# A change to a kernel

A Trainium2 kernel in Tile. Each change is traced through the code before it is run; then its result is given, and at the end why.

## The inputs

From the reference program:

~~~python
kernel_name = 'mk_xattn_ffn_d4_seqx_r8_cc85b9'
~~~

The reference program's inputs, by name, type and shape:

~~~text
x: float32 [32, 64, 128]
ctx_1024: float32 [32, 64, 128]
mask_Bx1xSxS2_ik0: int32 [32, 1, 64, 64]
L0_ffn_w1: float32 [512, 128]
L0_ffn_conv_w: float32 [512, 1, 3]
L0_ffn_conv_b: float32 [512]
L0_ffn_w2: float32 [128, 512]
L1_xattn_Wk: float32 [128, 128]
L1_xattn_Wq: float32 [128, 128]
L1_xattn_Wv: float32 [128, 128]
L1_xattn_Wu: float32 [128, 128]
L1_xattn_bu: float32 [128]
L1_ffn_Wg: float32 [128, 8]
L1_ffn_bg: float32 [8]
L1_ffn_W1: float32 [8, 128, 512]
L1_ffn_b1: float32 [8, 512]
L1_ffn_W2: float32 [8, 512, 128]
L1_ffn_b2: float32 [8, 128]
L2_xattn_Wq: float32 [16, 128, 8]
L2_xattn_Wk: float32 [16, 128, 8]
L2_xattn_Wv: float32 [16, 128, 8]
L2_xattn_Wo: float32 [128, 128]
L2_xattn_bo: float32 [128]
L2_ffn_phi: float32 [128, 64, 32]
L2_ffn_W: float32 [64, 128, 128]
L2_ffn_b: float32 [64, 128]
L3_xattn_Wq: float32 [128, 128]
L3_xattn_bq: float32 [128]
L3_xattn_Wk: float32 [128, 128]
L3_xattn_bk: float32 [128]
L3_xattn_Wv: float32 [128, 128]
L3_xattn_bv: float32 [128]
L3_xattn_Wo: float32 [128, 128]
L3_xattn_bo: float32 [128]
L3_ffn_proj_w: float32 [6, 128]
L3_ffn_anchors: float32 [6, 6]
L3_ffn_routing_temp: float32 []
L3_ffn_w1: float32 [6, 128, 64]
L3_ffn_w2: float32 [6, 64, 128]
~~~

## The kernel

This version passes the check below. Parts that the changes do not touch are left out, as marked.

~~~python
from contextlib import ExitStack
import concourse.bass as bass
import concourse.tile as tile
from concourse import mybir
from concourse._compat import with_exitstack
F32 = mybir.dt.float32
BF16 = mybir.dt.bfloat16
I32 = mybir.dt.int32
U32 = mybir.dt.uint32
AF = mybir.ActivationFunctionType
ALU = mybir.AluOpType
AX = mybir.AxisListType
P = 128
B, S, D = 32, 64, 128
NT = B * S // P
NG = 4
TG = NT // NG
# ... lines 18 to 24 left out
def _bc(ap, axis, n):
    u = ap.unsqueeze(axis)
    shape = list(u.shape)
    shape[axis] = n
    return u.to_broadcast(shape)
@with_exitstack
def tile_layers(ctx: ExitStack, tc: tile.TileContext, io, out):
    nc = tc.nc
    keep = ctx.enter_context(tc.tile_pool(name="keep", bufs=1, reuse_waits="tile"))
    small = ctx.enter_context(tc.tile_pool(name="small", bufs=4, reuse_waits="tile"))
# ... lines 35 to 37 left out
    pools = [
        ps_stack.enter_context(tc.tile_pool(name=n, bufs=k, space=bass.MemoryType.PSUM, reuse_waits="tile"))
# ... lines 40 to 47 left out
    def in_order(start, engine=mybir.EngineType.PE):
        ins = [i for i in nc.cur_bb.bb.instructions[start:] if i.engine == engine]
        for prev, i in zip(ins, ins[1:]):
            tc.add_manual_dep(
                i,
                prev.name,
                mybir.DependencyInfo(mybir.DependencyClass.NoSync, mybir.DependencyReason.DATA),
                reason="in order",
            )
    X = [keep.tile([P, TG, D], F32, name=f"X{g}") for g in range(NG)]
    x_rows = io["x"].rearrange("(g t p) d -> g p t d", t=TG, p=P)
# ... lines 59 to 62 left out
    nc.sync.dma_start(con, io["con"])
    nc.scalar.dma_start(X[2], x_rows[2])
    nc.sync.dma_start(X[3], x_rows[3])
    for g in range(NG):
        nc.sync.dma_start(ctxT[:, g * 512 : (g + 1) * 512], io["ctxT"][:, g * 512 : (g + 1) * 512])
# ... lines 68 to 74 left out
    def rsqrt(v, n, name):
        gi = small.tile([P, n], I32, tag="rs_i", name=f"{name}_i")
        nc.vector.tensor_scalar(gi, v.bitcast(I32), 1, None, ALU.logical_shift_right)
        gj = small.tile([P, n], I32, tag="rs_j", name=f"{name}_j")
        nc.vector.tensor_scalar(gj, gi, -1.0, float(0x5F3759DF), ALU.mult, ALU.add)
        y = gj.bitcast(F32)
        for k in range(3):
            t = small.tile([P, n], F32, tag="rs_t", name=f"{name}_t{k}")
            nc.vector.tensor_tensor(t, y, y, ALU.mult)
            u = small.tile([P, n], F32, tag="rs_u", name=f"{name}_u{k}")
            nc.vector.scalar_tensor_tensor(u, t, -0.5, v, ALU.mult, ALU.mult)
            z = small.tile([P, n], F32, tag="rs_y", name=f"{name}_y{k}")
# ... lines 87 to 89 left out
    def norm(g, name, scalar=False):
        st = small.tile([P, TG, 6], F32, tag="ln_s", name=f"{name}_s{g}")
        mv = small.tile([P, TG, 2], F32, tag="ln_m", name=f"{name}_m{g}")
# ... lines 93 to 96 left out
        v = small.tile([P, TG], F32, tag="ln_v", name=f"{name}_v{g}")
# ... lines 98 to 100 left out
        if scalar:
            shift = small.tile([P, TG], F32, tag="ln_b", name=f"{name}_b{g}")
            nc.vector.scalar_tensor_tensor(shift, mv[:, :, 0], -1.0, r, ALU.mult, ALU.mult)
            for t in range(TG):
                nc.scalar.activation(
                    xl[:, t, :], X[g][:, t, :], AF.Identity, bias=shift[:, t : t + 1], scale=r[:, t : t + 1]
                )
            return xl
        for t in range(TG):
            nc.vector.tensor_scalar(
                xl[:, t, :], X[g][:, t, :], mv[:, t, 0:1], r[:, t : t + 1], ALU.subtract, ALU.mult
            )
        return xl
    def transposed(tiles, name):
        ps = bank(f"{name}_T")
        for t, a in enumerate(tiles):
            nc.tensor.transpose(ps[:, t * P : (t + 1) * P], a, ident)
        return ps
    def norm_T(g, name, xl=None):
        if xl is None:
            xl = norm(g, name)
        ps = transposed([xl[:, t, :] for t in range(TG)], f"{name}{g}")
        xT = keep.tile([P, 512], F32, tag=f"xT{g}", name=f"{name}_xT{g}")
        nc.scalar.copy(xT, ps)
        return xl, xT
    def add_to(g, ps):
        nc.vector.tensor_tensor(
            X[g].rearrange("p t d -> p (t d)"), X[g].rearrange("p t d -> p (t d)"), ps, ALU.add
        )
    def row_to_partitions(ps, cols):
        for t in range(TG):
            nc.tensor.matmul(
                ps[:, t * P : (t + 1) * P],
                cols[:, t : t + 1].to_broadcast([P, P]),
                ident,
                start=True,
                stop=True,
            )
    f0_stack = ctx.enter_context(ExitStack())
    f0 = f0_stack.enter_context(tc.tile_pool(name="f0p", bufs=1, side="right", reuse_waits="tile"))
    l1_stack = ctx.enter_context(ExitStack())
    l1p = l1_stack.enter_context(tc.tile_pool(name="l1p", bufs=1, side="right", reuse_waits="tile"))
    kb1 = [l1p.tile([P, 8, 4, S], F32, name=f"kb1_{k}") for k in range(2)]
    vb1 = l1p.tile([P, B, 4, 2, 17], F32, name="vb1")
    k_dram = [dram.tile([P, 8, S], F32, name=f"k_dram{g}") for g in range(NG)]
    v_dram = [dram.tile([P, 8, S], F32, name=f"v_dram{g}") for g in range(NG)]
    q_dram = [dram.tile([P, 8, S], F32, name=f"q_dram{g}") for g in range(NG)]
    half1 = {}
    def l1_load(dst, src):
        for h in range(8):
            eng = nc.gpsimd if h % 2 else nc.sync
            eng.dma_start(
                dst(h, slice(h * 16, h * 16 + 16)), src.rearrange("(b k) h m -> h k b m", k=16)[h]
            )
# ... lines 155 to 162 stand in the diff
                ps[:, q * 256 : (q + 1) * 256], cq[:, q], wat[:, 1:3, :], start=True, stop=True
            )
        psv = ps.rearrange("p (q w h u) -> p w q h u", q=4, w=2, h=8)
        ks = pool.tile([P, 8, 4, 16], F32, tag="l1_ks", name=f"ks{g}", bufs=1)
        nc.scalar.copy(ks, psv[:, 0].rearrange("p q h u -> p h q u"))
        vs = pool.tile([P, 8, 16, 4], F32, tag="l1_vs", name=f"vs{g}", bufs=1)
        nc.scalar.copy(vs, psv[:, 1].rearrange("p q h u -> p h u q"))
        nc.sync.dma_start(k_dram[g], ks.rearrange("p h q u -> p h (q u)"))
        nc.sync.dma_start(v_dram[g], vs.rearrange("p h u q -> p h (u q)"))
        ps = transposed(
            [ks[:, 2 * a : 2 * a + 2].rearrange("p h q u -> p (h q u)") for a in range(4)], f"kv{g}"
        )
        psv = ps.rearrange("p (a b k) -> p a b k", a=4, b=8)
        for h in range(2):
            half = slice(h * 64, h * 64 + 64)
            nc.scalar.copy(
                vb1[half, g * 8 : g * 8 + 8, :, h, :16].rearrange("p b a k -> p a b k"), psv[half]
            )
    def l1_scores(p, qs):
        sc = banks2(f"s1_{p}")
        for t2 in range(2):
            for h in range(2):
                for b2 in range(2):
                    half = slice(h * 64, h * 64 + 64)
                    b = 4 * (p % 2) + 2 * t2 + b2
                    pe_at[0] = nc.tensor.matmul(
                        sc[b2 * 64 : b2 * 64 + 64, h * 512 + t2 * 256 : h * 512 + t2 * 256 + 256],
                        qs[half, b, :],
                        kb1[p // 2 % 2][half, b].rearrange("p h m -> p (h m)"),
                        start=True,
                        stop=True,
                    )
        return sc.rearrange("p (n m) -> p n m", m=S)
    def l1_turn(eT, e, h, name):
        ef = e.rearrange("p n m -> p (n m)")
        ps = transposed([ef[:, (4 * h + k) * P : (4 * h + k + 1) * P] for k in range(4)], name)
        nc.scalar.copy(eT[:, h].rearrange("p t a r -> p (t a r)"), ps)
    def l1_values(ps, i, eT):
        t2 = i % 2
        for hp in range(4):
            for b2 in range(2):
                nc.tensor.matmul(
                    ps[b2 * 64 : b2 * 64 + 64, t2 * 136 + hp * 34 : t2 * 136 + (hp + 1) * 34],
                    eT[:, hp // 2, t2, hp % 2, b2 * 64 : b2 * 64 + 64],
                    vb1[:, 2 * i + b2, hp].rearrange("p h k -> p (h k)"),
                    start=True,
                    stop=True,
                )
    def second_steps(pool):
        vt, sc_, e_, eT_, po_, o_ = {}, {}, {}, {}, {}, {}
        def load(g):
            vt[g] = pool.tile([P, 8, S], F32, tag="l1_vt", name=f"vt{g}")
            l1_load(lambda h, at: vt[g][at], v_dram[g])
            load_keys1(g)
        def scores(p):
            sc_[p] = l1_scores(p, vt[p // 2])
        def softmax(p):
            sv = sc_.pop(p)
            e = e_[p] = pool.tile([P, 16, S], F32, tag="l1_ve", name=f"ve{p}", bufs=2)
            mx = small.tile([P, 16], F32, tag="sm_x", name=f"vx{p}")
            nc.vector.tensor_reduce(mx, sv, AX.X, ALU.max)
            nc.scalar.copy(e, sv)
            nc.gpsimd.tensor_tensor(e, e, _bc(mx, 2, S), ALU.subtract)
            nc.scalar.activation(e, e, AF.Exp, scale=0.25)
        def turn(i):
            p, h = divmod(i, 2)
            if h == 0:
                eT_[p] = pool.tile([P, 2, 2, 2, P], F32, tag="l1_veT", name=f"veT{p}", bufs=1)
            l1_turn(eT_[p], e_[p], h, f"vt{p}_{h}")
        def values(i):
            p, t2 = divmod(i, 2)
# ... lines 234 to 249 stand in the diff
            nc.scalar.copy(oT, ps)
            ps = bank(f"vp{g}_o")
            for t in range(TG):
                nc.tensor.matmul(
                    ps[:, t * D : (t + 1) * D],
                    oT[:, t * P : (t + 1) * P],
                    wat[:, 3, :],
                    start=True,
                    stop=True,
                )
            a = half1[g] = keep.tile([P, TG, D], F32, tag=f"xT{g}", name=f"half1_{g}")
            nc.scalar.copy(a.rearrange("p t d -> p (t d)"), ps)
            nc.gpsimd.tensor_tensor(a, a, _bc(rows[:, R_BU : R_BU + D], 1, TG), ALU.add)
        def rest(p):
            for h in range(2):
# ... lines 265 to 273 stand in the diff
        at = 1 + 4 * (ly - 1)
        cT = ctxT[:, g * 512 : (g + 1) * 512]
        ps = bank(f"a{ly}k{g}")
        nc.tensor.matmul(ps, wat[:, at, :], cT, start=True, stop=True)
        ks = pool.tile([P, 512], F32, tag="ks16", name=f"a{ly}kT{g}")
        if ly == 2:
            nc.scalar.copy(ks, ps)
        else:
            nc.scalar.activation(ks, ps, AF.Identity, bias=vec[:, V_BK : V_BK + 1])
        nc.scalar.dma_start(kd[ly, g], ks)
        for q in range(2):
            ps = bank(f"a{ly}v{g}_{q}")
            for b in range(4):
                c = (4 * q + b) * S
                for h in range(2):
                    nc.tensor.matmul(
                        ps[h * 64 : h * 64 + 64, b * D : (b + 1) * D],
                        cT[:, c : c + S],
                        wat[:, at + 1, :],
                        start=True,
                        stop=True,
                    )
            psv = ps.rearrange("p (b a h k) -> p b a h k", b=4, a=8, h=2)
            for h in range(2):
                half = slice(h * 64, h * 64 + 64)
                nc.scalar.copy(vb[half, 4 * q : 4 * q + 4, :, h, :8], psv[half, :, :, h, :])
        nc.scalar.dma_start(vd[ly, g], vb.rearrange("p b a h k -> p (b a h k)"))
    identb = f0.tile([P, P], BF16, name="identb0")
    onesb = f0.tile([P, P], BF16, name="onesb")
    round_c = f0.tile([P, 1], F32, name="round_c")
    w1k = f0.tile([P, 3, 512], F32, name="w1k")
    cb3 = f0.tile([3, 512], BF16, name="cb3")
    w2q = f0.tile([P, 512], BF16, name="w2q")
    def mean_abs(name, pool):
        w = pool.tile([P, 512], F32, tag="w_f", name=f"{name}_f")
        nc.sync.dma_start(w, io[name])
        s = f0.tile([P, 1], F32, name=f"{name}_s")
        nc.vector.tensor_reduce(s, w, AX.X, ALU.add, apply_absolute_value=True)
        ps = bank(f"{name}_p")
        nc.tensor.matmul(ps[:, :1], ones, s, start=True, stop=True)
        return w, ps
    def quantised(name, w, ps, q):
        m = f0.tile([P, 1], F32, name=f"{name}_m")
        nc.vector.tensor_scalar(m, ps[:, :1], 1.0 / 65536, EPS_Q, ALU.mult, ALU.max)
        sc = f0.tile([P, 1], F32, name=f"{name}_sc")
        nc.vector.reciprocal(sc, m)
        step = f0.tile([P, 1], F32, name=f"{name}_st")
        nc.vector.reciprocal(step, sc)
        nc.vector.tensor_scalar(w, w, sc, ROUND, ALU.mult, ALU.add)
        nc.vector.tensor_scalar(w, w, -ROUND, 1.0, ALU.add, ALU.min)
        nc.vector.tensor_scalar(q if q is not None else w, w, -1.0, None, ALU.max)
        return w, step
    def conv0(pool, w1):
        cw = pool.tile([P, 3, 512], F32, tag="cw", name="cw", bufs=1)
        nc.sync.dma_start(
# ... lines 329 to 334 stand in the diff
            part = pool.tile([1, 512], BF16, name=f"cb_{k}", bufs=1)
            nc.scalar.copy(part, cb)
            nc.scalar.dma_start(cb3[k : k + 1, :], part)
            if k < 2:
                nc.gpsimd.tensor_tensor(cb, cb, part, ALU.subtract)
    def scales(am, name):
        m = small.tile([P, TG], F32, tag="q_m", name=f"{name}_m")
        nc.vector.tensor_scalar(m, am, EPS_Q, None, ALU.max)
        rc = small.tile([P, TG], F32, tag="q_r", name=f"{name}_r")
        nc.vector.reciprocal(rc, m)
        s = small.tile([P, TG], F32, tag="q_s", name=f"{name}_s")
        nc.vector.tensor_scalar(s, rc, 127.0, None, ALU.mult)
        inv = small.tile([P, TG], F32, tag="q_i", name=f"{name}_i")
        nc.vector.reciprocal(inv, s)
        return s, inv
    def token_scales(g):
        xl = norm(g, "n1")
        am = small.tile([P, TG], F32, tag="q_a", name=f"am{g}")
        nc.vector.tensor_reduce(am, xl, AX.X, ALU.max, apply_absolute_value=True)
        s1, inv1 = scales(am, f"q1_{g}")
        st1 = small.tile([P, TG], F32, tag="q_w", name=f"st1_{g}")
        nc.vector.tensor_scalar(st1, inv1, step1, None, ALU.mult)
        return xl, s1, st1
    with tc.tile_pool(name="dtw", bufs=1, reuse_waits="tile") as dp:
        db_stack = ExitStack()
        db = db_stack.enter_context(tc.tile_pool(name="dtwb", bufs=2, reuse_waits="tile"))
        cx = dp.tile([P, NT, D], F32, name="cx")
        c_rows = io["ctx"].rearrange("(g t p) d -> g p t d", t=TG, p=P)
        for g in range(NG):
            nc.sync.dma_start(cx[:, g * TG : (g + 1) * TG, :], c_rows[g])
        cost = dp.tile([B, S + 1, S + 1], F32, name="cost")
        nc.gpsimd.memset(cost[:, 0, :], BIG)
        nc.gpsimd.memset(cost[:, :, 0:1], BIG)
        nc.gpsimd.memset(cost[:, 0, 0:1], 0.0)
        rw = dp.tile([P, 16, S], F32, name="rw")
        nc.sync.dma_start(rw.rearrange("p i j -> p (i j)"), io["rw"].to_broadcast([P, 16 * S]))
        pblk = dp.tile([P, NT, P], F32, name="pblk")
        nc.gpsimd.memset(pblk, 0.0)
        nc.sync.dma_start(wat, io["wat"].rearrange("p (w e) -> p w e", e=D))
        nc.sync.dma_start(rows, io["rows"].to_broadcast([P, R_END]))
        nc.sync.dma_start(vec, io["vec"])
        nc.gpsimd.memset(onesb, 1.0)
        nc.gpsimd.memset(round_c, ROUND)
        nc.scalar.activation(round_c, round_c, AF.Sqrt)
        nc.gpsimd.memset(round_c, ROUND)
        dist = dp.tile([B, S, S], F32, tag="bij", name="dist")
        d_dram = dram.tile([B, S, S], F32, name="d_dram")
        d2ps = [bank(f"d2_{h}") for h in range(2)]
        for g in range(NG):
            h, q = divmod(g, 2)
            psv = d2ps[h].rearrange("p (t j) -> p t j", j=S)
            xl = norm(g, "n0", scalar=True)
            pt = transposed([xl[:, t, :] for t in range(TG)], f"n0{g}")
            xm = db.tile([P, 512], F32, tag="xm", name=f"xm{g}")
            nc.scalar.activation(xm, pt, AF.Copy, scale=-2.0)
            xsq = db.tile([P, 512], F32, tag="xsq", name=f"xsq{g}")
            nc.scalar.activation(xsq, pt, AF.Square)
            csq = db.tile([P, 512], F32, tag="csq", name=f"csq{g}")
            nc.scalar.activation(csq, ctxT[:, g * 512 : (g + 1) * 512], AF.Square)
            for r in range(2):
                nc.tensor.matmul(
                    psv[r * 64 : r * 64 + 64, q * TG : (q + 1) * TG, :],
                    ones[:, :64],
                    xsq.rearrange("p (t r j) -> p t r j", r=2, j=S)[:, :, r, :],
                    start=True,
                    stop=False,
                )
            for b in range(8):
                r, t = b % 2, b // 2
                at = (g * 8 + b) * S
                dst = psv[r * 64 : r * 64 + 64, q * TG + t, :]
                nc.tensor.matmul(
                    dst, ctxT[:, at : at + S], xm[:, b * S : (b + 1) * S], start=False, stop=False
                )
                nc.tensor.matmul(
                    dst, csq[:, b * S : (b + 1) * S], ones[:, :S], start=False, stop=b >= 6
                )
        start = len(nc.cur_bb.bb.instructions)
        for h in range(2):
            ps = d2ps[h]
            d2 = db.tile([P, 512], F32, tag="d2", name=f"d2s{h}")
            nc.vector.tensor_scalar(d2, ps, 0.0, None, ALU.max)
            sq = db.tile([P, 512], F32, tag="sq", name=f"sq{h}")
            nc.scalar.activation(sq, d2, AF.Sqrt)
            gi = db.tile([P, 512], I32, tag="gi", name=f"gi{h}")
            nc.vector.tensor_scalar(gi, d2.bitcast(I32), 1, None, ALU.logical_shift_right)
            nc.vector.tensor_scalar(gi, gi, -1.0, float(0x5F3759DF), ALU.mult, ALU.add)
            er = db.tile([P, 512], F32, tag="er", name=f"er{h}")
            nc.scalar.activation(er, sq, AF.Square)
            nc.vector.tensor_tensor(er, er, d2, ALU.subtract)
            nc.vector.tensor_tensor(er, er, gi.bitcast(F32), ALU.mult)
            nc.vector.scalar_tensor_tensor(sq, er, -0.5, sq, ALU.mult, ALU.add)
            for r in range(2):
                nc.sync.dma_start(
                    d_dram[16 * h : 16 * h + 16].rearrange("(t r) i j -> r i t j", r=2)[r],
                    sq[r * 64 : r * 64 + 64, :].rearrange("p (t j) -> p t j", j=S),
                )
# ... lines 432 to 442 stand in the diff
            nc.gpsimd.memset(kb, 0.0)
# ... lines 444 to 454 stand in the diff
        part = dp.tile([P, 17, S + 1], F32, name="part")
        for i in range(S):
            up = small.tile([B, S], F32, tag="dtw_m", name=f"up{i}")
            nc.vector.tensor_tensor(up, cost[:, i, 1:], cost[:, i, :S], ALU.min)
            nc.vector.tensor_tensor_scan(
                cost[:, i + 1, 1:], up, dist[:, i, :], BIG, ALU.min, ALU.add
            )
# ... lines 462 to 469 stand in the diff
        nc.vector.tensor_tensor(stp, cd, cu, ALU.min)
        nc.vector.tensor_tensor(stp, stp, cl, ALU.is_le)
        go = dp.tile([P, 16, S], F32, tag="tb", name="go")
        nc.vector.tensor_tensor(go, cd, cu, ALU.is_le)
        nc.vector.scalar_tensor_tensor(go, go, -0.75, rw, ALU.mult, ALU.add)
        nc.vector.tensor_tensor(go, go, stp, ALU.mult)
        gof = go.rearrange("p i j -> p (i j)")
        stf = stp.rearrange("p i j -> p (i j)")
        nc.vector.tensor_tensor_scan(stf, gof, gof, 0.0, ALU.max, ALU.max)
        nc.gpsimd.memset(go[:, :, 0:1], 0.0)
        nc.vector.tensor_tensor(go[:, :, 1:], stp[:, :, 1:], stp[:, :, : S - 1], ALU.subtract)
# ... lines 481 to 491 stand in the diff
        for i in range(S - 1, 0, -1):
            junk = small.tile([B, S], F32, tag="dtw_m", name=f"jk{i}")
            nc.vector.scalar_tensor_tensor(
# ... lines 495 to 503 stand in the diff
                nc.tensor.matmul(
                    ps[r * 64 : r * 64 + 64, k * NT : (k + 1) * NT],
                    at[:, k : k + S],
                    ident[:B, r:B:2],
# ... lines 508 to 513 stand in the diff
        pb = dp.tile([P, NT, S], F32, tag="tc", name="pb")
        al = {}
        for g in range(NG + 1):
            if g < NG:
                gt = slice(g * TG, (g + 1) * TG)
                io_b = _bc(iota, 1, TG)
                nc.vector.tensor_tensor(pa[:, gt], io_b, _bc(lohi[:, 0, gt], 2, S), ALU.is_ge)
                nc.vector.tensor_tensor(pb[:, gt], io_b, _bc(lohi[:, 1, gt], 2, S), ALU.is_le)
                for r in range(2):
                    half = slice(r * 64, r * 64 + 64)
                    eng = nc.gpsimd if r else nc.vector
                    eng.tensor_tensor(pblk[half, gt, half], pa[half, gt], pb[half, gt], ALU.mult)
                al[g] = bank(f"al{g}")
                for t in range(TG):
                    k = g * TG + t
                    nc.tensor.matmul(
                        al[g][:, t * D : (t + 1) * D], pblk[:, k, :], cx[:, k, :], start=True, stop=True
                    )
            if g:
                add_to(g - 1, al[g - 1])
            if g == 1:
# ... lines 535 to 544 stand in the diff
            nc.gpsimd.memset(vb16[h * 64 : h * 64 + 64, :, :, h, 8:], 1.0)
        for ly in (2, 3):
            for g in range(NG):
                keys16(ly, g, db, vb16)
        db_stack.close()
    aw = l1_stack.enter_context(tc.tile_pool(name="a1w", bufs=2, side="right", reuse_waits="tile"))
    wf = ctx.enter_context(tc.tile_pool(name="wf", bufs=1, reuse_waits="tile"))
    phi = wf.tile([P, 2048], F32, name="phi")
    bsm = wf.tile([64, D], F32, name="bsm")
    nc.gpsimd.dma_start(phi, io["phi"])
    nc.gpsimd.dma_start(bsm, io["b"])
    def project_steps(g, o, w, name, bias=None):
        oT = work.tile([P, 512], F32, tag="oT", name=f"{name}_oT")
        def turn():
            ps = transposed([o[:, t, :] for t in range(TG)], name)
            if bias is None:
                nc.scalar.copy(oT, ps)
            else:
                nc.scalar.activation(oT, ps, AF.Identity, bias=bias)
        def project():
            ps = bank(f"{name}_o")
            for t in range(TG):
                nc.tensor.matmul(
                    ps[:, t * D : (t + 1) * D], oT[:, t * P : (t + 1) * P], w, start=True, stop=True
                )
            add_to(g, ps)
        return [turn, project]
    def add_row(g, at):
        nc.gpsimd.tensor_tensor(X[g], X[g], _bc(rows[:, at : at + D], 1, TG), ALU.add)
    def l1_project(g):
        load_keys1(g)
        xl = norm(g, "n2")
        nc.gpsimd.tensor_tensor(X[g], X[g], half1.pop(g), ALU.add)
        ps = transposed([xl[:, t, :] for t in range(TG)], f"x1_{g}")
        xq = aw.tile([P, 4, 8, 16], F32, tag="xq", name=f"xq{g}")
        nc.scalar.copy(xq, ps.rearrange("p (b q k) -> p q b k", q=4, k=16))
        ps = bank(f"q1_{g}")
        for q in range(4):
            nc.tensor.matmul(
                ps[:, q * P : (q + 1) * P],
                xq[:, q].rearrange("p b k -> p (b k)"),
                wat[:, 0, :],
                start=True,
                stop=True,
            )
        qs = aw.tile([P, 8, 16, 4], F32, tag="qs", name=f"qs{g}")
        nc.scalar.copy(qs, ps.rearrange("p (q h u) -> p h u q", q=4, h=8))
        nc.sync.dma_start(q_dram[g], qs.rearrange("p h u q -> p h (u q)"))
        qv = aw.tile([P, 8, S], F32, tag="qv", name=f"qv{g}")
        l1_load(lambda h, at: qv[at], q_dram[g])
        return qv
    with tc.tile_pool(name="f0", bufs=2, reuse_waits="tile") as fw:
# ... lines 597 to 602 left out
        def tokens0(g):
# ... lines 604 to 614 left out
            psv = ps.rearrange("p (b s) -> p b s", s=S)
            nc.vector.tensor_copy(xp[:, 0, :, 1:], psv[:, :, : S - 1])
            nc.scalar.copy(xp[:, 1], psv)
            nc.scalar.copy(xp[:, 2, :, : S - 1], psv[:, :, 1:])
            act = fw.tile([P, TG, 512], F32, tag="act", name=f"act{g}")
            am2 = small.tile([P, TG], F32, tag="q_a2", name=f"am2_{g}")
            return xp, act, am2
        def hidden0(i):
# ... lines 623 to 638 left out
            if t == TG - 1:
                s2, inv2 = scales(am2, f"q2_{g}")
                st2 = small.tile([P, TG], F32, tag="q_w2", name=f"st2_{g}")
# ... lines 642 to 653 left out
        def turn0(i, n2):
# ... lines 655 to 658 left out
            nc.scalar.copy(n2T, ps[:, :512])
# ... lines 660 to 675 left out
        for i in range(NT + 7):
            if i < NT:
                hidden0(i)
            for lag, step in ((6, out0), (5, turn0), (4, quantised0)):
                if 0 <= i - lag < NT:
                    val[i - lag] = step(i - lag, val.pop(i - lag, None))
# ... lines 682 to 690 left out
    nc.gpsimd.dma_start(b2e, io["b2"])
    for e in range(0, 8, 2):
        nc.gpsimd.dma_start(w1e[:, e : e + 2], io["W1"][e : e + 2].rearrange("e p f -> p e f"))
        nc.gpsimd.dma_start(
            w2e[:, e : e + 2], io["W2"][e : e + 2].rearrange("e (c p) d -> p e c d", p=P)
        )
    def l1_softmax(p, qv):
        nm = f"s1_{p}"
        sv = l1_scores(p, qv)
        mx = small.tile([P, 16], F32, tag="sm_x", name=f"{nm}_x")
        nc.vector.tensor_reduce(mx, sv, AX.X, ALU.max)
        e = aw.tile([P, 16, S], F32, tag="sm_e1", name=f"{nm}_e", bufs=2)
        nc.vector.tensor_tensor(e, sv, _bc(mx, 2, S), ALU.subtract)
        nc.scalar.activation(e, e, AF.Exp, scale=0.25)
        return e
    def l1_divide(p, ps):
# ... lines 707 to 709 left out
        psv = ps[:, :272].rearrange("p (n k) -> p n k", k=17)
        rz = small.tile([P, 16], F32, tag="sm_r", name=f"d1_{p}_r")
        nc.vector.reciprocal(rz, psv[:, :, 16])
        nc.vector.tensor_tensor(
            outs[g][:, 2 * (p % 2) : 2 * (p % 2) + 2, :].rearrange("p t (h k) -> p (t h) k", k=16),
            psv[:, :, :16],
            _bc(rz, 2, 16),
# ... lines 717 to 721 left out
    nc.sync.dma_start(srt, io["srt"])
    wg = sp.tile([P, 8], F32, name="wg")
    nc.sync.dma_start(wg, io["Wg"])
    b1e = sp.tile([8, 512], F32, name="b1e")
    nc.sync.dma_start(b1e, io["b1"])
# ... lines 727 to 731 left out
    def top2(lg, n, tril, pool, name):
        gt = pool.tile([P, TG, n, n], F32, tag="tk_g", name=f"{name}_g")
        eq = pool.tile([P, TG, n, n], F32, tag="tk_e", name=f"{name}_e")
        other, own = _bc(lg, 2, n), _bc(lg, 3, n)
        nc.vector.tensor_tensor(gt, other, own, ALU.is_gt)
        nc.vector.tensor_tensor(eq, other, own, ALU.is_equal)
        nc.vector.tensor_tensor(
            eq.rearrange("p t a b -> p t (a b)"),
            eq.rearrange("p t a b -> p t (a b)"),
            _bc(tril, 1, TG),
# ... lines 742 to 746 left out
        m = small.tile([P, TG], F32, tag="tk_m", name=f"{name}_m")
        nc.vector.tensor_reduce(m, lg, AX.X, ALU.max)
        w = pool.tile([P, TG, n], F32, tag="tk_w", name=f"{name}_w", bufs=4)
        nc.vector.tensor_tensor(w, lg, _bc(m, 2, n), ALU.subtract)
        nc.scalar.activation(w, w, AF.Exp)
        nc.vector.scalar_tensor_tensor(w, rank, 1.5, w, ALU.is_lt, ALU.mult)
        z = small.tile([P, TG], F32, tag="tk_z", name=f"{name}_z")
        nc.vector.tensor_reduce(z, w, AX.X, ALU.add)
        rz = small.tile([P, TG], F32, tag="tk_rz", name=f"{name}_rz")
        nc.vector.reciprocal(rz, z)
        nc.vector.tensor_tensor(w, w, _bc(rz, 2, n), ALU.mult)
        return rank, w
    def weights_T(w, n, pool, name, copy=nc.vector.tensor_copy):
# ... lines 760 to 763 left out
        copy(wT, ps[:n, :])
        return wT
    def gate_steps(g):
# ... lines 767 to 778 left out
        def gate():
# ... lines 780 to 785 left out
            nc.vector.tensor_tensor(
                lg,
                ps[:, : TG * 8].rearrange("p (t e) -> p t e", e=8),
                _bc(rows[:, R_BG : R_BG + 8], 1, TG),
# ... lines 790 to 798 left out
            nc.vector.tensor_tensor(wo, oh, _bc(w, 2, 2), ALU.mult)
            wk = small.tile([P, TG, 2], F32, tag="wk", name=f"wk{g}", bufs=4)
# ... lines 801 to 803 left out
    def sort_steps(h):
        ph = phase[h]
        def places():
# ... lines 807 to 810 left out
            for t in range(TP):
                nc.tensor.matmul(
                    ps[:, (t + 1) * 8 : end].rearrange("p (t e) -> p t e", e=8),
                    ones,
                    _bc(ph["a"][:, t], 1, TP - t),
# ... lines 816 to 820 left out
            nc.vector.tensor_tensor(cmp, _bc(n_e, 2, 8), _bc(srt[:, Z_K : Z_K + 8], 1, 8), ALU.is_gt)
            te = sp.tile([P, 8], F32, tag="te", name=f"te{h}")
            nc.vector.tensor_reduce(te, cmp, AX.X, ALU.add)
            nc.vector.tensor_tensor(
                cmp, _bc(te, 1, 8), con[:, C_T8 : C_T8 + 64].rearrange("p (a b) -> p a b", b=8), ALU.mult
# ... lines 826 to 829 left out
            nc.vector.scalar_tensor_tensor(
                pos,
                _bc(tb, 1, TP),
# ... lines 833 to 838 left out
            nc.vector.tensor_tensor(po, ph["oh"], _bc(pos, 2, 2), ALU.mult)
            pf = sp.tile([P, TP, 2], F32, tag="pf", name=f"pf{h}")
            nc.vector.tensor_reduce(pf, po, AX.X, ALU.add)
            pu = ph["pos"] = small.tile([P, TP, 2], U32, tag="pu", name=f"pu{h}", bufs=2)
# ... lines 843 to 856 left out
            nc.vector.tensor_tensor(ge, _bc(iota_j[:1], 2, 8), _bc(last[:1], 1, NS), ALU.is_ge)
# ... lines 858 to 874 left out
        def slots_of():
            r = ph["r"] = sp.tile([P, TP * 2, P], BF16, tag="r", name=f"r{h}")
            nc.vector.tensor_tensor(
                r, _bc(srt[:, Z_I : Z_I + P], 1, TP * 2), _bc(ph["rf"], 2, P), ALU.is_equal
            )
            cj = sp.tile([P, TP * 2, NS], BF16, tag="cj", name=f"cj{h}")
            nc.vector.tensor_tensor(cj, _bc(iota_j, 1, TP * 2), _bc(ph["tf"], 2, NS), ALU.is_equal)
            c = ph["c"] = sp.tile([P, TP * 2, 2, NS], BF16, tag="c", name=f"c{h}")
            nc.vector.tensor_scalar(c[:, :, 0, :], cj, srt[:, Z_P : Z_P + 1], None, ALU.mult)
            nc.vector.tensor_tensor(
                c[:, :, 1, :], cj, _bc(srt[:, Z_T : Z_T + TP * 2], 2, NS), ALU.mult
# ... lines 886 to 953 left out
    def add_up_tokens(g):
        wk = share.pop(g)[1]
        yg = ys.pop(g)
# ... lines 957 to 971 left out
    outs, e_, eT_, po_ = {}, {}, {}, {}
    for g in range(NG):
# ... lines 974 to 977 left out
        later.setdefault(4 * g + 9, []).insert(0, lambda g=g, d=out_steps: d.pop(g)[1]())
    for i in range(NT + 7):
# ... lines 980 to 986 left out
        if 0 <= i - 4 < NT:
            p, t2 = divmod(i - 4, 2)
            if t2 == 0:
                po_[p] = bank(f"v1_{p}_v")
            l1_values(po_[p], i - 4, eT_[p])
            if t2:
                l1_divide(p, po_.pop(p))
        if i % TG == 3 and i + 5 < NT:
            ready[i // TG + 2] = l1_project(i // TG + 2)
        for step in later.pop(i, []):
# ... lines 997 to 1012 left out
    def queries16(ly, wq, row_at, bq=None):
# ... lines 1014 to 1019 left out
        def queries(g, pool=work, tag="oT"):
            ps = bank(f"a{ly}q{g}")
            nc.tensor.matmul(ps, wq, v.pop(g), start=True, stop=True)
            q = v["q"][g] = pool.tile([P, 512], F32, tag=tag, name=f"a{ly}qT{g}")
            if bq is None:
                nc.scalar.copy(q, ps)
# ... lines 1026 to 1030 left out
    with tc.tile_pool(name="f1w", bufs=2, reuse_waits="tile") as fw, tc.tile_pool(name="f1g", bufs=1, reuse_waits="tile") as fg:
# ... lines 1032 to 1037 left out
        def turn_tokens(m):
            xg, nt = gathered.pop(m), 3 if m % 6 == 5 else 4
# ... lines 1040 to 1043 left out
            nc.scalar.copy(xgT[m][:, : nt * P], ps[:, : nt * P])
        def hidden(n):
            h, j, m, t = tile_of(n)
            if t == 0:
                at_e[m] = nc.values_load_multi_w_load_instructions(
                    phase[h]["ei"][0:1, j : j + TG],
                    engines=(mybir.EngineType.PE,),
# ... lines 1051 to 1060 left out
        def turn_hidden(n):
            h, j, m, t = tile_of(n)
            s = hs.pop(n)
# ... lines 1064 to 1069 left out
        def outputs(n):
# ... lines 1071 to 1073 left out
            a = hT.pop(n)
# ... lines 1075 to 1082 left out
            if t == TG - 1 or j == NS - 1:
                nt = t + 1
                y = fw.tile([P, TG, D], F32, tag="ys", name=f"ys{m}")
                nc.vector.tensor_copy(
                    y[:, :nt].rearrange("p t d -> p (t d)"), yo.pop(m)[:, : nt * D]
# ... lines 1088 to 1118 left out
        for n in range(2 * NS + 3):
            for step in later.pop(NT + 7 + n, []) + ahead.pop(n, []):
# ... lines 1121 to 1132 left out
        for n in sorted(ahead):
            for step in ahead.pop(n):
# ... lines 1135 to 1145 left out
    def load_experts(c):
        wsm[c] = fa.tile([P, 8, D], F32, tag="wsm", name=f"wsm{c}", bufs=3)
        nc.sync.dma_start(wsm[c], io["W"][c * 8 : c * 8 + 8].rearrange("n p e -> p n e"))
    def logits(c, g):
        ps = banks2(f"l{c}_{g}")
        psv = ps.rearrange("p (t s) -> p t s", t=TG)
        for k in range(TG):
            nc.tensor.matmul(
                psv[:, k, :],
# ... lines 1155 to 1160 left out
        if c == 0:
            nc.vector.tensor_reduce(nmr[:, c, at], psv, AX.X, ALU.max, negate=True)
        else:
            rm = small.tile([P, TG], F32, tag="f2_rm", name=f"rm{c}_{g}")
            nc.vector.tensor_reduce(rm, psv, AX.X, ALU.max, negate=True)
            nc.vector.tensor_tensor(nmr[:, c, at], rm, nmr[:, c - 1, at], ALU.min)
        lg = fa.tile([P, TG, CS], F32, tag="lg", name=f"lg{c}_{g}", bufs=7)
        nc.scalar.copy(lg.rearrange("p t s -> p (t s)"), ps)
        e = fa.tile([P, TG, CS], F32, tag="e", name=f"e{c}_{g}", bufs=4)
        for k in range(TG):
            t = g * TG + k
            nc.scalar.activation(e[:, k, :], psv[:, k, :], AF.Exp, bias=nmr[:, c, t : t + 1])
# ... lines 1173 to 1197 left out
    def attention16(ly, q16, wo, bv=None, mask=None, after=None, before={}):
        qTs, (normalise, turn_over, queries) = q16
        kbs, vbs = kv16[ly]
        with tc.tile_pool(name=f"a{ly}", bufs=2, reuse_waits="tile", side="right") as aw:
            os_, es, eTs, later = {}, {}, {}, {}
            po = [None]
            def scores(i):
# ... lines 1205 to 1207 left out
                if mask is not None:
                    for h in range(2):
                        nc.tensor.matmul(
                            sc[:, h * 512 : (h + 1) * 512].rearrange("p (h m) -> p h m", m=S),
                            mask[0],
                            _bc(mask[1][:, g * TG + t, :], 1, 8),
# ... lines 1214 to 1228 left out
                mx = small.tile([P, 16], F32, tag="sm_x", name=f"{nm}_x")
                nc.vector.tensor_reduce(mx, scv, AX.X, ALU.max)
                e = aw.tile([P, 16, S], F32, tag="sm_e", name=f"{nm}_e", bufs=3)
                nc.vector.tensor_tensor(e, scv, _bc(mx, 2, S), ALU.subtract)
                nc.scalar.activation(e, e, AF.Exp, scale=8.0**-0.5)
                es[i] = e
            def turn_e(i):
                ef = es.pop(i).rearrange("p h m -> p (h m)")
                eT = eTs[i] = aw.tile([P, 8, P], F32, tag="eT", name=f"a{ly}_{i}_eT")
                for half in range(2):
# ... lines 1239 to 1242 left out
                    nc.scalar.copy(
                        eT[:, 4 * half : 4 * half + 4, :].rearrange("p k r -> p (k r)"), ps
                    )
            def values(i):
                g, t = divmod(i, TG)
                eT, t2 = eTs.pop(i), t % 2
                if t == 0:
                    os_[g] = aw.tile([P, TG, D], F32, tag="o", name=f"a{ly}o{g}")
                if t2 == 0:
                    po[0] = bank(f"a{ly}_{i}_o")
                ps = po[0]
                for hp in range(8):
                    for b2 in range(2):
                        nc.tensor.matmul(
                            ps[b2 * 64 : b2 * 64 + 64, t2 * 144 + hp * 18 : t2 * 144 + (hp + 1) * 18],
# ... lines 1258 to 1262 left out
                if t2:
                    psv = ps[:, :288].rearrange("p (h k) -> p h k", k=9)
                    rz = small.tile([P, 32], F32, tag="sm_r2", name=f"a{ly}_{i}_r")
                    nc.vector.reciprocal(rz, psv[:, :, 8])
                    nc.vector.tensor_tensor(
                        os_[g][:, t - 1 : t + 1, :].rearrange("p t (h k) -> p (t h) k", k=8),
                        psv[:, :, :8],
                        _bc(rz, 2, 8),
                        ALU.mult,
                    )
            for g in range(NG):
# ... lines 1274 to 1281 left out
                later.setdefault(4 * g + 8, []).append(lambda: later.pop("po")[1]())
                for k, step in enumerate(after(g)):
                    later.setdefault(4 * g + 8 + k, []).append(step)
            start = len(nc.cur_bb.bb.instructions)
            for i in range(NT + 3):
                if i in before:
                    before[i]()
                if i < NT:
                    scores(i)
# ... lines 1291 to 1294 left out
                for step in later.pop(i, []):
                    step()
            in_order(start)
# ... lines 1298 to 1300 left out
    with tc.tile_pool(name="mask", bufs=1, reuse_waits="tile", side="right") as mp:
        mi = mp.tile([P, NT, S], I32, name="mi")
        nc.sync.dma_start(mi, io["mask"].rearrange("(t p) k -> p t k", p=P))
# ... lines 1304 to 1326 left out
    for k in range(2):
        yk = fb.tile([P, 8, 2, D + 8], F32, name=f"ybuf{k}")
        nc.gpsimd.tensor_copy(
            yk[:, :, :, D:],
            _bc(con[:, C_IN : C_IN + 16].rearrange("p (j n) -> p j n", j=2), 1, 8),
# ... lines 1332 to 1334 left out
    def turn(c, g):
        e = es.pop((c, g))
# ... lines 1337 to 1342 left out
        nc.scalar.copy(cT.rearrange("p j r -> p (j r)"), pt)
        cTs[c, g] = cT
    def less_max(c, g):
        lg = lgs[c, g]
        nc.vector.tensor_tensor(lg, lg, _bc(cmx[c][:, 0, :], 1, TG), ALU.subtract)
# ... lines 1348 to 1352 left out
    def column_sum(c):
        s = sums.pop(c)
# ... lines 1355 to 1358 left out
        nc.vector.reciprocal(cmx[c][:, 0, :], zb[:, :CS])
    def dispatch(c, g):
        lg = lgs[c, g]
        nc.vector.tensor_tensor(lg, lg, _bc(cmx[c][:, 0, :], 1, TG), ALU.mult)
    def slots(s):
# ... lines 1364 to 1376 left out
        for r in range(2):
            nc.scalar.copy(sl[:, r].rearrange("p q s -> p (q s)"), ps[r])
        sls[s] = sl
    def experts(s):
        c, g = divmod(s, NG)
        sl, y = sls.pop(s), ybuf[s % 2]
        for h in range(2):
# ... lines 1384 to 1394 left out
            copy = nc.scalar.copy if h == 0 or (s + 1) % NG == 2 else nc.vector.tensor_copy
            copy(y[:, 4 * h : 4 * h + 4, :, :D], pyv)
    def combine(s):
        c, g = divmod(s, NG)
        y, cT = ybuf[s % 2], cTs.pop((c, g))
# ... lines 1400 to 1430 left out
    def finish_group(g):
        at = slice(g * TG, (g + 1) * TG)
        d = small.tile([P, TG, NC], F32, tag="f2_d", name=f"f2d{g}")
# ... lines 1434 to 1440 left out
        nc.vector.tensor_tensor(cs[:, at], cs[:, at], _bc(d, 3, 8), ALU.mult)
        z = small.tile([P, TG], F32, tag="f2_z", name=f"f2z{g}")
        nc.vector.tensor_reduce(z, cs[:, at].rearrange("p t c n -> p t (c n)"), AX.X, ALU.add)
        nc.vector.reciprocal(z, z)
        nc.vector.tensor_tensor(
            cs[:, at].rearrange("p t c n -> p t (c n)"),
            cs[:, at].rearrange("p t c n -> p t (c n)"),
            _bc(z, 2, 64),
# ... lines 1449 to 1451 left out
    def add_biases(g, z):
# ... lines 1453 to 1460 left out
        nc.scalar.copy(csT, ps[:64, :])
# ... lines 1462 to 1525 left out
    for s in range(NC * NG + 3):
# ... lines 1527 to 1534 left out
        if g > 0:
            add_biases(g - 1, zs.pop(g - 1))
# ... lines 1537 to 1546 left out
    pools.extend(
        ctx.enter_context(tc.tile_pool(name=f"{n}3", bufs=k, space=bass.MemoryType.PSUM, reuse_waits="tile"))
        for n, k in (("psb", 2), ("psm", 4))
    )
    fp = ctx.enter_context(tc.tile_pool(name="f3", bufs=2, reuse_waits="tile"))
    pw = fp.tile([P, 6], F32, name="pw", bufs=1)
    nc.sync.dma_start(pw, io["projT"])
    w1 = fp.tile([P, 6, 64], F32, name="w1x", bufs=1)
    nc.sync.dma_start(w1, io["w1x"].rearrange("e p f -> p e f"))
    w2 = fp.tile([P, 3, D], F32, name="w2x", bufs=1)
    nc.sync.dma_start(w2, io["w2x"].rearrange("(c a) f d -> (a f) c d", a=2))
    sel = fp.tile([6, 3 * P], F32, name="sel", bufs=1)
    nc.sync.dma_start(sel, io["sel"])
    rt = fp.tile([P, 1], F32, name="rt", bufs=1)
    nc.vector.tensor_scalar(rt, rows[:, R_RT : R_RT + 1], 0.1, None, ALU.max)
    nc.vector.reciprocal(rt, rt)
    anchors = rows[:, R_AN : R_AN + 36].rearrange("p (e d) -> p e d", d=6)
    o_rows = out.rearrange("(g t p) d -> g p t d", t=TG, p=P)
    def experts3(g):
# ... lines 1566 to 1570 left out
        def gate():
# ... lines 1572 to 1581 left out
            nc.vector.tensor_tensor(pr, _bc(q, 2, 6), _bc(anchors, 1, TG), ALU.mult)
# ... lines 1583 to 1587 left out
        def hidden():
            hw = v["hw"] = fp.tile([P, 3, 512], F32, tag="hw", name=f"hw{g}")
            for c in range(3):
                ps = bank(f"h3_{g}_{c}")
                nc.tensor.matmul(
                    ps,
                    w1[:, 2 * c : 2 * c + 2, :].rearrange("p e f -> p (e f)"),
# ... lines 1595 to 1599 left out
        def weigh():
            wT = weights_T(v["w"], 6, fp, f"tk3_{g}", nc.scalar.copy)
            for c in range(3):
                ps = bank(f"w3_{g}_{c}")
                nc.tensor.matmul(ps, sel[:, c * P : (c + 1) * P], wT, start=True, stop=True)
                if g < NG - 1:
                    wh = fp.tile([P, 512], F32, tag="wh", name=f"wh{g}_{c}")
                    nc.scalar.copy(wh, ps)
# ... lines 1608 to 1610 left out
        def project():
            ps = bank(f"o3_{g}")
            for t in range(TG):
                for c in range(3):
                    nc.tensor.matmul(
                        ps[:, t * D : (t + 1) * D],
                        v["hw"][:, c, t * P : (t + 1) * P],
                        w2[:, c, :],
                        start=(c == 0),
                        stop=(c == 2),
                    )
            add_to(g, ps)
            nc.sync.dma_start(o_rows[g], X[g])
        return [normalise, lambda: None, turn_over, gate, hidden, weigh, project]
# ... lines 1625 to 1632 left out
        after=experts3,
    )
def _arrays(i):
# ... lines 1636 to 1642 left out
    a["ctxq"] = c.reshape(4, 8, 4, 16, D).transpose(0, 4, 2, 1, 3).reshape(4, D, 4, P)
# ... lines 1644 to 1690 left out
    a["w1T"] = i["L0_ffn_w1"].T
# ... lines 1692 to 1703 left out
def kernel(**inputs):
# ... lines 1705 to 1709 left out
    io = {
# ... lines 1711 to 1714 left out
    with tile.TileContext(nc) as tc:
        tile_layers(tc, io, out)
    r = run_bass_kernel_spmd(nc, [{f"in_{k}": v for k, v in arrays.items()}], core_ids=[0])
    return r.results[0]["out"].reshape(B, S, D)
~~~

## The check

Each version is built for the chip and then run in the instruction-level simulator with its race detector on. The run must end, and the outputs must be finite and agree with the reference within bounds. A version can fail by a data race, a semaphore race, a deadlock, NaN or inf, wrong values, a read of memory that it has not written, or a refusal by the build. The simulator fills memory that was never written with NaN and refuses most reads of bytes that still belong to an earlier tile. Tile gives a tile its slot at its first write; tiles of one tag take their slots in the order in which the code first writes them, while other ready work may be reordered; a deadlock over slots is found when the kernel is built.

## Change 1, to the kernel above

~~~diff
--- before.py
+++ after.py
@@ -155,8 +155,8 @@
     def load_keys1(g):
         l1_load(lambda h, at: kb1[g % 2][at, :, h % 4, :], k_dram[g])
     def l1_keys(g, pool):
-        cq = pool.tile([P, 4, P], F32, tag="l1_cq", name=f"cq{g}", bufs=2)
-        nc.sync.dma_start(cq, io["ctxq"][g])
+        cq = pool.tile([P, 4, P], F32, tag="l1_cq", name=f"cq{g}", bufs=3)
+        nc.gpsimd.dma_start(cq, io["ctxq"][g])
         ps = banks2(f"kv{g}")
         for q in range(4):
             nc.tensor.matmul(
@@ -234,16 +234,18 @@
             if t2 == 0:
                 po_[p] = bank(f"vo{p}")
             l1_values(po_[p], i, eT_[p])
-            if t2:
-                g = p // 2
-                if p % 2 == 0:
-                    o_[g] = pool.tile([P, TG, D], F32, tag="l1_vo", name=f"vo{g}", bufs=1)
-                psv = po_.pop(p)[:, :272].rearrange("p (n k) -> p n k", k=17)
-                rz = small.tile([P, 16], F32, tag="sm_r", name=f"vr{p}")
-                nc.vector.reciprocal(rz, psv[:, :, 16])
-                o = o_[g][:, 2 * (p % 2) : 2 * (p % 2) + 2, :].rearrange("p t (h k) -> p (t h) k", k=16)
-                nc.scalar.copy(o, psv[:, :, :16])
-                nc.gpsimd.tensor_tensor(o, o, _bc(rz, 2, 16), ALU.mult)
+        def divide(p):
+            g = p // 2
+            if p % 2 == 0:
+                o_[g] = pool.tile([P, TG, D], F32, tag="l1_vo", name=f"vo{g}", bufs=1)
+            psv = po_.pop(p)[:, :272].rearrange("p (n k) -> p n k", k=17)
+            rz = small.tile([P, 16], F32, tag="sm_r", name=f"vr{p}")
+            nc.vector.reciprocal(rz, psv[:, :, 16])
+            o = o_[g][:, 2 * (p % 2) : 2 * (p % 2) + 2, :].rearrange("p t (h k) -> p (t h) k", k=16)
+            nc.scalar.copy(o, psv[:, :, :16])
+            nc.gpsimd.tensor_tensor(o, o, _bc(rz, 2, 16), ALU.mult)
+            if p % 2:
+                project(g)
         def project(g):
             ps = transposed([o_[g][:, t, :] for t in range(TG)], f"vp{g}")
             oT = work.tile([P, 512], F32, tag="oT", name=f"vp{g}_oT")
@@ -265,9 +267,7 @@
                 turn(2 * p + h)
             for t2 in range(2):
                 values(2 * p + t2)
-            if p % 2:
-                project(p // 2)
-        return load, scores, softmax, rest
+        return load, scores, softmax, rest, divide
     kd = {(ly, g): dram.tile([P, 512], F32, name=f"kd{ly}_{g}") for ly in (2, 3) for g in range(NG)}
     vd = {(ly, g): dram.tile([P, 8 * 8 * 18], F32, name=f"vd{ly}_{g}") for ly in (2, 3) for g in range(NG)}
     def keys16(ly, g, pool, vb):
@@ -329,6 +329,7 @@
             cw.rearrange("p k f -> p (k f)"), io["conv"][:, : 3 * 512].to_broadcast([P, 3 * 512])
         )
         nc.gpsimd.tensor_tensor(w1k, cw, _bc(w1, 1, 3), ALU.mult)
+    def bias0(pool):
         cb = pool.tile([1, 512], F32, name="cb", bufs=1)
         nc.sync.dma_start(cb, io["conv"][:, 3 * 512 :])
         for k in range(3):
@@ -432,11 +433,12 @@
             if h == 0:
                 w1, w1_sum = mean_abs("w1T", db)
                 w2, w2_sum = mean_abs("w2T", db)
+        start_sp = len(nc.cur_bb.bb.instructions)
         for q in range(4):
             nc.sync.dma_start(dist[:, q * 16 : q * 16 + 16], d_dram[:, q * 16 : q * 16 + 16])
-        w1, step1 = quantised("w1T", w1, w1_sum, None)
+        w1q, step1 = quantised("w1T", w1, w1_sum, None)
         _, step2 = quantised("w2T", w2, w2_sum, w2q)
-        conv0(db, w1)
+        conv0(db, w1q)
         db_stack.close()
         db = db_stack.enter_context(tc.tile_pool(name="dtwv", bufs=2, reuse_waits="tile"))
         for kb in kb1:
@@ -444,11 +446,11 @@
         nc.gpsimd.memset(vb1, 0.0)
         for h in range(2):
             nc.gpsimd.memset(vb1[h * 64 : h * 64 + 64, :, :, h, 16:], 2.0)
-        second_load, second_scores, second_softmax, second_rest = second_steps(db)
+        second_load, second_scores, second_softmax, second_rest, second_divide = second_steps(db)
         for g in range(NG):
             l1_keys(g, db)
-            if g < 2:
-                second_load(g)
+        for g in range(2):
+            second_load(g)
         for p in range(2):
             second_scores(p)
         second_load(2)
@@ -462,8 +464,11 @@
             if i % 16 == 15:
                 q = i // 16
                 nc.sync.dma_start(part[q * 32 : q * 32 + 32], cost[:, q * 16 : q * 16 + 17, :])
+        in_order(start_sp, mybir.EngineType.SP)
         for p in range(2):
             second_softmax(p)
+            second_rest(p)
+            second_scores(p + 2)
         iota = con[:, C_IO : C_IO + S]
         cd, cu, cl = part[:, :16, :S], part[:, :16, 1:], part[:, 1:, :S]
         stp = dp.tile([P, 16, S], F32, tag="tc", name="stp")
@@ -481,11 +486,16 @@
         gob = dp.tile([B, S, S], F32, tag="bij", name="gob")
         for q in range(3, -1, -1):
             nc.scalar.dma_start(gob[:, q * 16 : q * 16 + 16, :], go[q * 32 : q * 32 + 32])
-        for p in range(2, 6):
-            second_rest(p - 2)
-            second_scores(p)
+        for p in range(2, 4):
             second_softmax(p)
+        for p in range(2):
+            second_divide(p)
+        for p in range(2, 4):
+            second_rest(p)
+            second_scores(p + 2)
+            second_softmax(p + 2)
         second_load(3)
+        bias0(db)
         at = dp.tile([B, S + 1], F32, name="at")
         nc.gpsimd.memset(at[:, S:], float(S - 1))
         nc.gpsimd.memset(at[:, 0:1], 0.0)
@@ -495,9 +505,10 @@
                 junk, iota[:B], at[:, i + 1 : i + 2], gob[:, i, :], ALU.is_le, ALU.mult,
                 accum_out=at[:, i : i + 1],
             )
-        for p in range(4, 6):
-            second_rest(p)
-            second_scores(p + 2)
+            if i in (40, 20):
+                second_divide(3 if i == 20 else 2)
+                second_rest(5 if i == 20 else 4)
+                second_scores(7 if i == 20 else 6)
         ps = bank("ends")
         for k in range(2):
             for r in range(2):
@@ -508,6 +519,10 @@
                     start=True,
                     stop=True,
                 )
+        for p in range(4, 6):
+            second_divide(p)
+        second_softmax(6)
+        second_rest(6)
         lohi = dp.tile([P, 2, NT], F32, name="lohi")
         nc.vector.tensor_copy(lohi, ps[:, : 2 * NT].rearrange("p (k t) -> p k t", k=2))
         pa = dp.tile([P, NT, S], F32, tag="tb", name="pa")
@@ -535,10 +550,10 @@
                 ahead0 = token_scales(0)
         in_order(start, mybir.EngineType.DVE)
         nc.vector.tensor_copy(identb, ident)
-        second_softmax(6)
         second_softmax(7)
-        second_rest(6)
         second_rest(7)
+        for p in range(6, 8):
+            second_divide(p)
         vb16 = dp.tile([P, 8, 8, 2, 9], F32, name="vb16")
         nc.gpsimd.memset(vb16, 0.0)
         for h in range(2):
~~~

### Trace

1. Hunks in order.
 - `l1_keys`: `cq` goes from 2 to 3 buffers and its load moves from the SP queue to the Pool queue.
 - `second_steps`: the tail of `values` becomes `divide(p)`, which now calls `project(g)` for odd p. `rest` loses that call, and the returned tuple gains a fifth name. Touched: bank `vo{p}`, tags `l1_vo`, `sm_r`, `oT`, `xT{g}`.
 - `conv0` is split, so `cb`, `cb_k` and `cb3` go to `bias0(pool)`.
 - `start_sp` is set before the `dist` loads, and `w1q` renames the result for w1.
 - All four `l1_keys` come before `second_load(0)` and `second_load(1)`.
 - `in_order(start_sp, SP)` follows the DTW loop. `rest(p)` and `scores(p + 2)` for p 0,1 now follow their softmax there.
 - Later softmax, divide, rest, load and scores calls are rearranged. Two bundles go inside the backtrack loop at i = 40 and 20, and p = 6 goes before `lohi`.
 - The tail becomes `softmax(7)`, `rest(7)`, then divides 6 and 7.

2. The `cq` load. The source `io["ctxq"][g]` is F32 going into an F32 tile of [P, 4, P]. There is no transpose, so a Pool-queue DMA is legal. It writes the same tile that the matmuls read as `cq[:, q]`. Group 3 takes the slot of group 0 after the kv0 matmuls. Closed by the unchanged operands.

3. Names. Does `divide` call `project` before it exists? `project` is defined in the same function body before any call runs, so the closure resolves. `second_divide` is unpacked fifth, matching `return load, scores, softmax, rest, divide`. `w1q` receives what `quantised` returns and goes to `conv0(db, w1q)`. In `bias0`, `part` is local and does not disturb the outer `part` of the DTW. `divide` has its own scope too, so the outer `ps = bank("ends")` survives until `lohi` reads it.

4. Full call order, written out: load0, load1, scores0, scores1, load2; DTW; softmax0, rest0, scores2, softmax1, rest1, scores3; softmax2, softmax3, divide0, divide1 (project0); rest2, scores4, softmax4, rest3, scores5, softmax5; load3; at i = 40 divide2, rest4, scores6; at i = 20 divide3 (project1), rest5, scores7; ends; divide4, divide5 (project2), softmax6, rest6; alignment loop; softmax7, rest7, divide6, divide7 (project3). The loop `range(S - 1, 0, -1)` visits 63 to 1, so both 40 and 20 occur. Each p has scores, softmax, rest and divide once, in that order.

5. Are keys overwritten too early? `kb1[g % 2]` and `vt` (2 buffers) hold two groups. load2 rewrites `kb1[0]` and vt0's slot after scores0 and scores1 in code. load3 rewrites `kb1[1]` and vt1's slot after scores2 and scores3. scores4 and scores5 use group 2, loaded before the DTW; scores6 and scores7 use group 3, loaded before the backtrack. `vb1` is written for all four groups before any `rest`. Loads read `k_dram` and `v_dram` after their stores in code, and those are tracked tiles. The data is the right group's at every read.

6. Double-bank tiles `s1_p`. Live in code order: {0,1}, {1,2}, {2,3}, then after softmax2 and softmax3 none; scores4 and scores5 are each consumed at once; {6,7} until softmax6. The maximum is 2, the same as scores0 and scores1 in the passing code. The `ve` tag has 2 buffers: ve2 needs rest0, ve3 needs rest1, ve4 needs rest2, ve5 needs rest3, ve6 needs rest4, ve7 needs rest5. Each comes earlier. `veT` with one buffer is filled and consumed within each `rest`.

7. Single banks are the tighter question, since `vo{p}` now lives from `rest` to `divide`. Counting in code order:
 - rest0 and rest1 leave vo0 and vo1, with one turn bank in flight: 3.
 - After divide0 and divide1, project0 uses a transient bank.
 - rest2 and rest3 leave vo2 and vo3: peak 3.
 - i = 40: divide2 frees vo2, rest4 adds vo4: 2 plus a turn bank.
 - i = 20: divide3 frees vo3, rest5 adds vo5: again 3 at most.
 - `ends` with vo4 and vo5: 3; divides 4 and 5 drop that to `ends`, and project2 adds its own.
 - rest6: `ends`, vo6 and a turn bank. The alignment loop holds vo6, al[g-1] and al[g]: 3.
 - rest7: vo6, vo7 and a turn: 3.
 The pool size is in left-out lines. The passing code already has `d2_0`, `d2_1` and a transposed bank live together in code order, so 3 slots are likely if transposes and `d2` share `bank`, which they do by name. With two turn banks overlapping, the second simply waits for `nc.scalar.copy`, which no later instruction blocks.

8. Could the order edges close a cycle? The new SP chain is dist loads, k and v stores for g 0..3, SP halves of load0, load1, load2, then the four `part` stores. load2 waits for the PE scores0 and scores1, which need banks freed by the Activation copies of `kv{g}`, not by DTW or softmax. The `part` stores depend on the rows that DVE writes and on the Pool memsets of `cost`. Every edge, SP and DVE alike, points backwards in code order. Per tag, slots are also taken in code order, and the counts of steps 6 and 7 fit. So the earliest unissued instruction can always go, and no cycle arises. The edges are NoSync and replace no data dependency; they only fix issue order.

9. `l1_vo` with one buffer: vo0 is allocated in divide0 and read by project0 inside divide1, before divide2 allocates the next. The groups 1, 2 and 3 repeat this. Within divide, `nc.scalar.copy(o, ...)` from PSUM precedes the Pool multiply on SBUF operands `o` and `rz`. Pool touches no PSUM. `half1[g]` is written in order 0..3, all before `l1_project` pops it.

10. `bias0(db)` runs with `db` being pool `dtwv`, open until after `keys16`. `cb3` is in `f0` and its readers, in the f0 phase, come afterwards. Space in bytes per partition, `dtwv`: cq 6144, l1_ks 2048, l1_vs 2048, vt 4096, ve 8192, veT 4096, vo 2048, ks16 4096, cb 2048, cb_k 3072; total 37888. The printed `dtwb` tiles before the change: seven double tags 28672, w_f 4096, cw 6144, cb and parts 5120; total 44032. The new peak, 38912, is lower than the old, so space closes.

11. Shared tags in `dp`: `gob` replaces `dist` after the DTW, `pa` replaces `go` and `pb` replaces `stp`; their positions did not move. `sm_x`, `sm_r` and `dtw_m` tiles are short-lived with 4 buffers. A softmax reduces the PSUM tile that its own matmuls write; two live tiles never share a bank, and same-bank accesses within a tile are tracked.

12. Weighing: no fault was met. The riskiest new access is the longer hold of `vo{p}` banks, notably vo6 across the alignment loop; step 7 closes it at three live banks, and `divide` frees each in code order. The residue is the unseen pool sizes and the handling of SP edges on DMAs. The forecast is that the version passes.

Verdict before the run: it passes the check (chance of passing: 83 in 100).

### Result

The version passed the check.

## Why change 1 passed

A near version deadlocked:

~~~text
DeadlockException: Deadlock detected!
  line 1728, in kernel: with tile.TileContext(nc) as tc:
~~~

From that version to this one:

~~~diff
--- before.py
+++ after.py
@@ -330,4 +330,5 @@
         )
         nc.gpsimd.tensor_tensor(w1k, cw, _bc(w1, 1, 3), ALU.mult)
+    def bias0(pool):
         cb = pool.tile([1, 512], F32, name="cb", bufs=1)
         nc.sync.dma_start(cb, io["conv"][:, 3 * 512 :])
@@ -438,4 +439,5 @@
         w1q, step1 = quantised("w1T", w1, w1_sum, None)
         _, step2 = quantised("w2T", w2, w2_sum, w2q)
+        conv0(db, w1q)
         db_stack.close()
         db = db_stack.enter_context(tc.tile_pool(name="dtwv", bufs=2, reuse_waits="tile"))
@@ -494,5 +496,5 @@
             second_softmax(p + 2)
         second_load(3)
-        conv0(db, w1q)
+        bias0(db)
         at = dp.tile([B, S + 1], F32, name="at")
         nc.gpsimd.memset(at[:, S:], float(S - 1))
~~~

`quantised("w1T", w1, w1_sum, None)` works in place and returns the same `w_f` tile, which lives in pool `dtwb`. So `w1q` is not a copy. It is safe if it is read for the last time before `db_stack.close()` hands that space to `dtwv`. In this version `conv0(db, w1q)` stands before the close. The later `bias0(db)` works only on `cb`, loaded from `io["conv"]` into `dtwv`, and on its parts, also in `dtwv`, and writes `cb3`, which is in `f0`. Nothing from `dtwb` is touched after the close.

The near version called `conv0(db, w1q)` after `second_load(3)`, with `db` already meaning `dtwv`. There `nc.gpsimd.tensor_tensor(w1k, cw, _bc(w1, 1, 3), ALU.mult)` still had to read the old `w_f` tile. That tile could not be released before this read, while `dtwv` tiles written earlier in the code, or `cw` itself, needed the space. The message is only `Deadlock detected!` at `with tile.TileContext(nc) as tc:`; it names no pair, so which `dtwv` tile waits on `w_f` is likely rather than shown.

The rule comes from the code and this pair of runs: the last read of a closed pool's tile must not itself depend on tiles that reuse its space. Backward-pointing dependencies alone do not ensure it.

On a chip. No chip run of this version is shown, and a pass in the simulator leaves that open.

The trace in hindsight. The forecast was right, but the decisive place was passed over. Step 3 notes that `w1q` "goes to `conv0(db, w1q)`" and never asks which side of `db_stack.close()` that read is on.

Step 7 is false at "rest7: vo6, vo7 and a turn: 3": both turns precede `values`, which opens vo7, so code order has 2 at a time. The same slip makes its 3 for rest0 and rest1, its "peak 3" for rest2 and rest3, its "2 plus a turn bank" at i = 40 and its "`ends`, vo6 and a turn bank" one too high. The bound of 3 still stands, from `ends` with vo4 and vo5 and from the alignment loop.

Step 8 is false at "The new SP chain is dist loads, k and v stores": the `cw` load in `conv0` also lies between `start_sp` and `in_order`. Its "no cycle arises" leaves out space released by a closed pool.

Step 10's totals, 37888, 44032 and 38912, recount correctly. The bank bound leaned on left-out pool lines; the pass settles that and the SP edges for the build.

To carry over. When a helper call is moved or split around a pool's close and reopening under the same variable, trace each tile argument to the pool that made it, and check that its last read comes before the close.
